# A change to a kernel

A Trainium2 kernel in raw Bass. Each change is traced through the code before it is run; then its result is given, and at the end why.

## The inputs

The reference program's inputs, by name, type and shape:

~~~text
L0_attn_x: float32 [2, 1024, 256]
L0_attn_Wqk: float32 [256, 256]
L0_attn_bqk: float32 [256]
L0_attn_Wv: float32 [256, 256]
L0_attn_bv: float32 [256]
L0_attn_Wu: float32 [256, 256]
L0_attn_bu: float32 [256]
L0_attn_Wo: float32 [256, 256]
L0_attn_bo: float32 [256]
L0_attn_ln_g: float32 [256]
L0_attn_ln_b: float32 [256]
L0_ffn_gate_w: float32 [8, 256]
L0_ffn_w1: float32 [8, 512, 256]
L0_ffn_w2: float32 [8, 256, 512]
L0_ffn_w3: float32 [8, 512, 256]
~~~

## The kernel

This version passes the check below. Parts that the changes do not touch are left out, as marked.

~~~python
# ... lines 1 to 3 stand in the diff
F32 = mybir.dt.float32
F16 = mybir.dt.float16
I32 = mybir.dt.int32
ALU = mybir.AluOpType
ACT = mybir.ActivationFunctionType
AX = mybir.AxisListType
P = 128
D = 256
KD = D // P
TOKENS = 2048
BATCHES = 2
TT = TOKENS // P
TB = TT // BATCHES
NP = TT // 2
HD = 16
E = 8
I = 512
IC = I // P
TOPK = 2
ST = TOPK * TOKENS // P + E - 1
PADS = ST - TOPK * TOKENS // P
WCOLS = 2 * KD * I + IC * D
W1, W3, W2 = 0, KD * I, 2 * KD * I
ROW = D + 2
# ... lines 28 to 34 stand in the diff
NEWTON = 3
RSQRT_OPS = 2 + 3 * NEWTON
def build(nc, x, wattn, wexp, params, bias_rows, out):
    ctx = ExitStack()
    with ctx:
        def sb(name, shape, dt=F32):
            return ctx.enter_context(nc.sbuf_tensor(name, shape, dt))
        def psum(name):
            return ctx.enter_context(nc.psum_tensor(name, [P, 512], F32))
        def sem(name):
            return ctx.enter_context(nc.semaphore(name))
        def view(base, start, shape, dt=F32):
            n = 1
            for s in shape:
                n *= s
            words = n if dt != F16 else n // 2
            v = base[:, start:start + words]
            if dt != F32:
                v = v.bitcast(dt)
            if len(shape) == 2:
                v = v.rearrange("p (a b) -> p a b", b=shape[1])
            if len(shape) == 3:
                v = v.rearrange("p (a b c) -> p a b c", b=shape[1], c=shape[2])
            return v
        w16 = sb("w16", [P, E, 2, WCOLS], F16)
        stage = sb("stage", [P, 2 * WCOLS])
        attn32 = w16[:, E - 1, :, :].rearrange("p h c -> p (h c)").bitcast(F32)[:, 0:KD * AC]
        wa16 = sb("wa16", [P, 2, KD * AC], F16)
        area = sb("area", [P, TT * D])
        xrow = sb("xrow", [P, TT, ROW])
        xT = sb("xT", [P, 2 * KD, TOKENS], F16)
# ... lines 66 to 72 stand in the diff
        strict = sb("strict", [P, P], F16)
        ones = sb("ones", [P, P], F16)
        kv_mask = sb("kv_mask", [P, P])
        rev = sb("rev", [P, E])
        before = sb("before", [P, E, E])
        step128 = sb("step128", [P, TT])
        tile_no = sb("tile_no", [P, ST])
        pad_no = sb("pad_no", [P, PADS])
        stats = sb("stats", [P, TT, 6])
        mv = sb("mv", [P, TT, 2])
# ... lines 83 to 96 stand in the diff
        uT = view(area, 0, [KD, 2 * P])
        n32 = view(area, 512, [2, D])
        n16 = view(area, 1024, [2, 2 * D], F16)
        yT = view(area, 1536, [KD, 2 * P])
# ... lines 101 to 105 left out
        rstd2 = view(area, 3608, [2])
        xg = [view(stage, 256 * r, [2 * KD, P], F16) for r in range(4)]
        meta = [view(stage, 1024 + 4 * r, [2]) for r in range(4)]
        s32 = [view(stage, 1040 + 512 * r, [I]) for r in range(2)]
# ... lines 110 to 115 stand in the diff
        ps_a, ps_b = bank[0:2], bank[2:4]
        ps_y = bank[4:6]
        ps_c0, ps_c1 = bank[6], bank[7]
        slots = nc.dram_tensor("slots", [ST * P, ROW], F32, kind="Internal").ap()
        x_first = sem("x_first")
        x_rest = sem("x_rest")
        attn_loaded = sem("attn_loaded")
        bias_loaded = sem("bias_loaded")
        stage0_loaded = sem("stage0_loaded")
        stage_loaded = sem("stage_loaded")
# ... lines 126 to 142 stand in the diff
        gexp_ready = sem("gexp_ready")
        mask_ready = sem("mask_ready")
        ranks_done = sem("ranks_done")
        gate_ready = sem("gate_ready")
        slot_ready = sem("slot_ready")
        scattered1 = sem("scattered1")
        gate2_placed = sem("gate2_placed")
# ... lines 150 to 156 stand in the diff
        kvl_ready = sem("kvl_ready")
        kT_done = [sem(f"kT_done{r}") for r in range(2)]
        kv_mm = sem("kv_mm")
        kvm_ready = sem("kvm_ready")
# ... lines 161 to 166 stand in the diff
        h_ready = sem("h_ready")
        hh_ready = sem("hh_ready")
        hl_ready = sem("hl_ready")
        y_done = sem("y_done")
        y_ready = sem("y_ready")
        y_added = sem("y_added")
# ... lines 173 to 177 left out
        c_rstd = sem("c_rstd")
# ... lines 179 to 190 left out
        def wait(eng, semaphore, value):
            if not (isinstance(value, int) and value <= 0):
                eng.wait_ge(semaphore, value)
        def hold(eng, semaphore, value):
            eng.wait_ge(semaphore, value)
            eng.sem_inc(held, 1)
        x_tiles = x.rearrange("(t p) d -> p t d", p=P)
# ... lines 198 to 200 left out
        xrow16 = xrow[:, :, 0:D].bitcast(F16)
        def loops(make):
            make(0, 0)
            return [(1, NP // BATCHES, 0), (NP // BATCHES, NP, 1)]
        block = ctx.enter_context(nc.Block())
# ... lines 206 to 220 stand in the diff
                    sp.dma_start_transpose(xT[:, :, bass.ds(t * P, P)],
# ... lines 222 to 228 stand in the diff
            sp.dma_start(out[TOKENS:TOKENS + P, :], padrow[:, 0:D]).then_inc(base_written, 16)
            def transpose_k(i, first):
                for r in range(2):
# ... lines 232 to 235 left out
                    sp.dma_start_transpose(kT[:, :, bass.ds(t * P, P)],
                                           kvrow[r][:, 0:2 * D]).then_inc(kT_done[r], 16)
            transpose_k(0, True)
            with sp.Fori(1, NP) as i:
# ... lines 240 to 262 stand in the diff
        def _(pool):
# ... lines 264 to 270 stand in the diff
            g.iota(rev[:], pattern=[[-1, E]], base=E, channel_multiplier=0,
                   allow_small_or_imprecise_dtypes=True).then_inc(pool_const, 1)
            g.iota(step128[:], pattern=[[P, TT]], base=0, channel_multiplier=0,
                   allow_small_or_imprecise_dtypes=True).then_inc(pool_const, 1)
            g.iota(tile_no[:], pattern=[[1, ST]], base=0, channel_multiplier=0,
                   allow_small_or_imprecise_dtypes=True).then_inc(pool_const, 1)
            g.iota(pad_no[:], pattern=[[P, PADS]], base=0, channel_multiplier=1,
                   allow_small_or_imprecise_dtypes=True).then_inc(pool_const, 1)
            g.iota(xrow[:, :, D:D + 1].bitcast(I32), pattern=[[P, TT], [0, 1]], base=0,
                   channel_multiplier=1).then_inc(pool_const, 1)
            pool.wait_ge(pool_const, 11)
            g.affine_select(out=ident[:], in_=ident[:], compare_op=ALU.not_equal, fill=1.0, base=0,
                            pattern=[[-1, P]], channel_multiplier=1).then_inc(pool_const, 1)
            g.affine_select(out=strict[:], in_=strict[:], compare_op=ALU.is_gt, fill=0.0, base=0,
                            pattern=[[1, P]], channel_multiplier=-1).then_inc(pool_const, 1)
            g.affine_select(out=before[:], in_=before[:], compare_op=ALU.is_gt, fill=0.0, base=0,
                            pattern=[[1, E], [-1, E]], channel_multiplier=0).then_inc(pool_const, 1)
            blocks = kv_mask[:, :].rearrange("p (g d) -> p g d", d=HD)
            g.affine_select(out=blocks, in_=blocks, compare_op=ALU.is_ge, fill=0.0, base=0,
                            pattern=[[-HD, P // HD], [0, HD]], channel_multiplier=1).then_inc(pool_const, 1)
            g.iota(padrow[:, D:D + 1].bitcast(I32), pattern=[[0, 1]], base=TOKENS,
                   channel_multiplier=1).then_inc(pool_const, 1)
            pool.wait_ge(pool_const, 16)
            g.affine_select(out=blocks, in_=blocks, compare_op=ALU.is_ge, fill=0.0, base=HD - 1,
                            pattern=[[HD, P // HD], [0, HD]], channel_multiplier=-1).then_inc(consts_ready, 1)
            with pool.Fori(0, TT) as t:
# ... lines 297 to 302 stand in the diff
            pool.wait_ge(xl_ready, TT)
            pool.wait_ge(gate_ready, 2)
# ... lines 305 to 309 left out
            g.tensor_copy(xrow[:, :, D + 1:D + 2], gate2[:].unsqueeze(2)).then_inc(gate2_placed, 1)
# ... lines 311 to 318 left out
            def add_attention(p):
                hold(pool, fin_ready, p + 1)
                g.dma_start(out_pairs[:, bass.ds(p, 1), :, :].rearrange("p a j d -> p (a j) d"), fin,
                            accum_op=ALU.add).then_inc(fin_added, 16)
# ... lines 323 to 328 left out
            for lo, hi, b in loops(step):
                with pool.Fori(lo, hi) as p:
                    step(p, b)
            for t in range(4 * NP, ST):
                add_expert(t, t % 4, t % 2)
# ... lines 334 to 386 stand in the diff
            def kv_halves(b):
# ... lines 388 to 415 stand in the diff
            def u_gates(p):
                act.wait_ge(u_done, p + 1)
                wait(act, z_ready, p)
                for c in range(KD):
                    a.activation(uT[:, c, :], ps_c0[:, c * 2 * P:(c + 1) * 2 * P], ACT.Silu,
                                 bias=par[:, 0, c:c + 1], scale=1.0 / SCALE).then_inc(uT_ready, 1)
            def n_hi(p):
                act.wait_ge(n_ready, 2 * (p + 1))
                wait(act, nT_done, p)
                a.activation(n16[:, :, 0:D], n32, ACT.Copy).then_inc(nh_ready, 1)
            def y_norm(p):
                act.wait_ge(nT_done, p + 1)
                wait(act, z_ready, p)
                for c in range(KD):
                    a.activation(yT[:, c, :], ps_c0[:, c * 2 * P:(c + 1) * 2 * P], ACT.Identity,
                                 bias=par[:, 2, c:c + 1], scale=par[:, 1, c:c + 1]).then_inc(yT_ready, 1)
            def z_hi(p):
                act.wait_ge(z_ready, p + 1)
                wait(act, f_done, p)
                a.activation(z16[:, 0, :], z32, ACT.Copy).then_inc(zh_ready, 1)
# ... lines 436 to 457 stand in the diff
                with act.Fori(lo, hi) as p:
# ... lines 459 to 472 stand in the diff
                    n[0] = n[0] + 1
                    instruction.then_inc(done, 1)
                    dve.wait_ge(done, n[0])
                link(v.tensor_scalar(ve, var, eps, None, ALU.add))
                link(v.tensor_scalar(y.bitcast(I32), ve.bitcast(I32), -0.5, float(0x5f3759df),
                                     ALU.mult, ALU.add))
                for _ in range(NEWTON):
# ... lines 480 to 520 stand in the diff
                for s in shape:
                    n *= s
                at[0] += n
# ... lines 524 to 530 left out
            first, second, i1, i2, gap, ge1 = [tmp([TT]) for _ in range(6)]
            slotf = tmp([TOPK, TT])
            total, tiles, base, end, rows, freed = [tmp([E]) for _ in range(6)]
# ... lines 534 to 539 left out
            def per_tile(u):
                return u.unsqueeze(2).broadcast_to([P, TT, E])
# ... lines 542 to 548 stand in the diff
            chain(v.tensor_tensor(hit1, sc, per_tile(first), ALU.is_equal))
            chain(v.tensor_tensor(pick, hit1, per_expert(rev[:]), ALU.mult))
            chain(v.tensor_reduce(i1, pick, AX.X, ALU.max))
# ... lines 552 to 558 stand in the diff
            chain(v.tensor_tensor(hit2, per_expert(rev[:]), per_tile(i2), ALU.is_equal))
            v.tensor_tensor(m16[:], hit1, hit2, ALU.add).then_inc(mask_ready, 1)
            dve.wait_ge(gexp_ready, 1)
            chain(v.tensor_scalar(ge1, gate2[:], SCALE, SCALE, ALU.mult, ALU.add))
            chain(v.reciprocal(gap, ge1))
            v.tensor_copy(xrow[:, :, D + 1:D + 2], gap.unsqueeze(2)).then_inc(gate_ready, 1)
            v.tensor_tensor(gate2[:], gate2[:], gap, ALU.mult).then_inc(gate_ready, 1)
# ... lines 566 to 578 left out
            v.tensor_copy(slot[:], slotf).then_inc(slot_ready, 1)
# ... lines 580 to 586 left out
            v.tensor_tensor(padslot[:], padn, pad_no[:], ALU.add).then_inc(slot_ready, 1)
            chain(v.tensor_tensor(end, base, tiles, ALU.add))
            chain(v.tensor_tensor(expf, end[:, 0:E - 1].unsqueeze(1).broadcast_to([P, ST, E - 1]),
# ... lines 590 to 617 stand in the diff
            def kv_halves(b):
                dve.wait_ge(kv_mm, TB * (b + 1))
                for c in range(KD):
                    v.tensor_tensor(kvm[:, c, :], ps_kv[c][:, 0:P], kv_mask[:], ALU.mult
                                    ).then_inc(kvm_ready, 1)
# ... lines 623 to 635 stand in the diff
                dve.wait_ge(s_ready, t + 1)
                wait(dve, hh_ready, t - 1)
                v.scalar_tensor_tensor(h32[r2], ps_b[r2][:], 1.0 / SCALE, s32[r2],
                                       ALU.mult, ALU.mult).then_inc(h_ready, 1)
            def h_lo(t, r2):
                dve.wait_ge(hh_ready, t + 1)
                v.tensor_tensor(h16[r2][:, 1, :], h32[r2], h16[r2][:, 0, :], ALU.subtract
                                ).then_inc(hl_ready, 1)
            def center(p):
                dve.wait_ge(o_done, p + 1)
                for j in range(2):
                    v.bn_stats(stats2[:, j, :], ps_c1[:, j * D:(j + 1) * D]).then_inc(c_stats, 1)
                for j in range(2):
                    hold(dve, c_stats, 2 * p + j + 1)
# ... lines 650 to 656 stand in the diff
            def n_lo(p):
                dve.wait_ge(nh_ready, p + 1)
                v.tensor_tensor(n16[:, :, D:2 * D], n32, n16[:, :, 0:D], ALU.subtract
                                ).then_inc(nl_ready, 1)
            def z_mul(p):
                dve.wait_ge(yT_ready, 2 * (p + 1))
                dve.wait_ge(uT_ready, 2 * (p + 1))
                v.tensor_tensor(z32, yT[:, :, :].rearrange("p c t -> p (c t)"),
                                uT[:, :, :].rearrange("p c t -> p (c t)"), ALU.mult).then_inc(z_ready, 1)
            def z_lo(p):
                dve.wait_ge(zh_ready, p + 1)
                v.tensor_tensor(z16[:, 1, :], z32, z16[:, 0, :], ALU.subtract).then_inc(zl_ready, 1)
# ... lines 669 to 674 left out
            def step(p, b):
# ... lines 676 to 685 left out
                h_mul(t + 3, 1)
# ... lines 687 to 693 stand in the diff
                with dve.Fori(lo, hi) as p:
                    step(p, b)
            for t in range(4 * NP, ST):
# ... lines 697 to 699 left out
        def _(pe):
# ... lines 701 to 713 stand in the diff
            pe.wait_ge(mask_ready, 1)
            mm(ps_route[:, 0:TT * E], strict[:], m16[:, :, :].rearrange("p t e -> p (t e)"),
# ... lines 716 to 719 left out
            for s in range(TT):
                last = mm(ps_route[:, TT * E:TT * E + E], ones[:], m16[:, s, :],
# ... lines 722 to 733 stand in the diff
                for c in range(KD):
                    for n, (w, d) in enumerate(PASSES):
                        last = mm(ps_kv[c][:, 0:P], kvrow[r][:, w * D + c * P:w * D + (c + 1) * P],
# ... lines 737 to 742 stand in the diff
                qv(2 * i0 + 1, 1)
# ... lines 744 to 750 left out
                    kv(2 * i, 0, False, False)
# ... lines 752 to 779 stand in the diff
            def u_proj(p):
                wait(pe, yT_ready, 2 * p)
                for c in range(KD):
                    for k in range(KD):
                        at = k * AC + WU + c * P
                        for n, (w, d) in enumerate(PASSES):
                            last = mm(ps_c0[:, c * 2 * P:(c + 1) * 2 * P], wa16[:, w, at:at + P],
                                      xT[:, KD * d + k, bass.ds(p * 2 * P, 2 * P)],
                                      start=(k == 0 and n == 0), stop=(k == KD - 1 and n == 2))
                last.then_inc(u_done, 1)
            def q_kv(p, b):
                wait(pe, fin_ready, p)
# ... lines 792 to 799 left out
            def turn(p):
                pe.wait_ge(nl_ready, p + 1)
                pe.wait_ge(uT_ready, 2 * (p + 1))
                for c in range(KD):
                    for j in range(2):
                        for w in range(2):
                            last = mm(ps_c0[:, c * 2 * P + j * P:c * 2 * P + (j + 1) * P],
                                      n16[:, j, w * D + c * P:w * D + (c + 1) * P], ident[:],
                                      start=(w == 0), stop=(w == 1))
                last.then_inc(nT_done, 1)
            def project(p):
                pe.wait_ge(zl_ready, p + 1)
                for j in range(2):
                    for c in range(KD):
                        at = c * AC + WO
                        for n, (w, d) in enumerate(PASSES):
                            last = mm(ps_c1[:, j * D:(j + 1) * D],
                                      z16[:, d, c * 2 * P + j * P:c * 2 * P + (j + 1) * P],
                                      wa16[:, w, at:at + D],
                                      start=(c == 0 and n == 0), stop=(c == KD - 1 and n == 2))
# ... lines 820 to 852 stand in the diff
    from concourse.bass_utils import run_bass_kernel_spmd
# ... lines 854 to 857 left out
    rows = [get("ffn_gate_w").T, get("attn_Wu"), get("attn_Wqk"), get("attn_Wv"), get("attn_Wo")]
    wattn = np.concatenate(rows, axis=1).reshape(KD, P, AC).transpose(1, 0, 2).reshape(P, KD * AC)
# ... lines 860 to 862 left out
    wexp = np.concatenate([chunks(get("ffn_w1").transpose(0, 2, 1)), chunks(get("ffn_w3").transpose(0, 2, 1)),
                           chunks(get("ffn_w2").transpose(0, 2, 1))], axis=2)
    params = np.stack([get(n).reshape(KD, P).T for n in ("attn_bu", "attn_ln_g", "attn_ln_b")], axis=1)
    bias_rows = np.concatenate([get("attn_bqk"), get("attn_bv"), get("attn_bo")])
# ... lines 867 to 876 left out
~~~

## The check

Each version is built for the chip and then run in the instruction-level simulator with its race detector on. The run must end, and the outputs must be finite and agree with the reference within bounds. A version can fail by a data race, a semaphore race, a deadlock, NaN or inf, wrong values, a read of memory that it has not written, or a refusal by the build. The simulator fills memory that was never written with NaN and refuses most reads of bytes that still belong to an earlier tile.

## Change 1, to the kernel above

~~~diff
--- before.py
+++ after.py
@@ -1,3 +1,4 @@
+import math
 from contextlib import ExitStack
 import concourse.bass as bass
 from concourse import mybir
@@ -28,7 +29,9 @@
 AC = E + 4 * D
 GATE, WU, WQ, WO = 0, E, E + D, E + 3 * D
 SCALE = 64.0
-KV_SCALE = 1.0 / 64.0
+K_SCALE = SCALE
+V_SCALE = 2.0 * SCALE
+KV_SCALE = 1.0 / K_SCALE
 EPS = 1e-5
 BIG = 1e30
 CH = 4
@@ -66,7 +69,8 @@
         kT = sb("kT", [P, 2 * KD, TOKENS], F16)
         xn32 = kT[:, :, :].rearrange("p c t -> p (c t)").bitcast(F32).rearrange("p (t d) -> p t d", d=D)
         padrow = sb("padrow", [P, ROW])
-        qv_bias = sb("qv_bias", [P, 2 * D])
+        qv_bias = sb("qv_bias", [1, 2 * D])
+        qv_bias16 = sb("qv_bias16", [1, 2, 2 * D], F16)
         o_bias = sb("o_bias", [P, D])
         par = sb("par", [P, 3, KD])
         ident = sb("ident", [P, P], F16)
@@ -83,14 +87,16 @@
         rstd = sb("rstd", [P, TT])
         m16 = sb("m16", [P, TT, E], F16)
         slot = sb("slot", [P, TOPK, TT], I32)
+        gap_in = sb("gap_in", [P, TT])
         gate2 = sb("gate2", [P, TT])
+        warm = sb("warm", [P, 1])
         padslot = sb("padslot", [P, PADS], I32)
         tile_expert = sb("tile_expert", [P, ST], I32)
         kv16 = sb("kv16", [P, BATCHES, 2, KD * P], F16)
         kvm = sb("kvm", [P, KD, P])
-        minus1 = sb("minus1", [P, 1])
-        newton = sb("newton", [P, 2, CH])
-        qv0 = [view(area, 512 * r, [2 * D]) for r in range(2)]
+        log_scale = sb("log_scale", [P, 1])
+        newton = sb("newton", [P, 2, TT])
+        shift = sb("shift", [P, TT])
         eth = [view(area, 1024 + 512 * r, [2 * D]) for r in range(2)]
         kv32 = [view(area, 2048 + 512 * r, [2 * D]) for r in range(2)]
         kvrow = [view(area, 3072 + 512 * r, [4 * D], F16) for r in range(2)]
@@ -110,6 +116,7 @@
         h32 = [view(stage, 2064 + 512 * r, [I]) for r in range(2)]
         h16 = [view(stage, 3088 + 512 * r, [2, I], F16) for r in range(2)]
         ysb = [view(stage, 4112 + 256 * r, [D]) for r in range(2)]
+        hT = [view(stage, 4624 + 512 * r, [2 * IC, P], F16) for r in range(2)]
         bank = [psum(f"bank{i}") for i in range(8)]
         ps_gate, ps_route = bank[0], bank[1]
         ps_qv, ps_kv = bank[2:4], bank[4:6]
@@ -126,17 +133,23 @@
         pool_const = sem("pool_const")
         consts_ready = sem("consts_ready")
         bias_ready = sem("bias_ready")
+        bias_hi = sem("bias_hi")
+        bias_lo = sem("bias_lo")
+        warm_done = sem("warm_done")
         attn_hi = sem("attn_hi")
         attn_lo = sem("attn_lo")
         w_hi = sem("w_hi")
+        w_scaled = sem("w_scaled")
+        w_lo_pool = sem("w_lo_pool")
         w_lo = sem("w_lo")
+        shift_ready = sem("shift_ready")
         st_done = sem("st_done")
         mv_done = sem("mv_done")
         rstd_done = sem("rstd_done")
         xn_ready = sem("xn_ready")
         xh_ready = sem("xh_ready")
         xl_ready = sem("xl_ready")
-        xT_done = [sem(f"xT_done{r}") for r in range(2)]
+        xT_done = [sem(f"xT_done{r}") for r in range(CH)]
         scores_done = sem("scores_done")
         route_step = sem("route_step")
         gap_ready = sem("gap_ready")
@@ -150,7 +163,6 @@
         scattered2 = sem("scattered2")
         base_written = sem("base_written")
         qv_done = sem("qv_done")
-        qv_taken = sem("qv_taken")
         exps_ready = sem("exps_ready")
         kv32_ready = sem("kv32_ready")
         kvh_ready = sem("kvh_ready")
@@ -161,6 +173,8 @@
         kv_hi = sem("kv_hi")
         kv_ready = sem("kv_ready")
         xg_loaded = [sem(f"xg_loaded{r}") for r in range(4)]
+        meta_loaded = [sem(f"meta_loaded{r}") for r in range(4)]
+        hT_done = [sem(f"hT_done{r}") for r in range(2)]
         a_done = sem("a_done")
         b_done = sem("b_done")
         s_ready = sem("s_ready")
@@ -206,15 +220,16 @@
         @block.sync
         def _(sp):
             sp.dma_start(view(area, 0, [CH, D]), x_tiles[:, 0:CH, :]).then_inc(x_first, 16)
-            for c in range(1, TT // CH):
-                sp.dma_start(view(area, c * CH * D, [CH, D]),
-                             x_tiles[:, c * CH:(c + 1) * CH, :]).then_inc(x_rest, 16)
+            sp.dma_start(view(area, CH * D, [TT - CH, D]), x_tiles[:, CH:TT, :]).then_inc(x_rest, 16)
+            sp.dma_start(attn32, wattn).then_inc(attn_loaded, 16)
+            sp.dma_start(qv_bias[:], bias_rows[0:2 * D].unsqueeze(0)).then_inc(bias_loaded, 16)
             sp.dma_start(par[:], params).then_inc(bias_loaded, 16)
-            sp.dma_start(qv_bias[:], bias_rows[0:2 * D].partition_broadcast(P)).then_inc(bias_loaded, 16)
             sp.dma_start(o_bias[:], bias_rows[2 * D:3 * D].partition_broadcast(P)).then_inc(bias_loaded, 16)
+            sp.dma_start(stage[:, 0:WCOLS], wexp[0]).then_inc(stage0_loaded, 16)
+            sp.dma_start(stage[:, WCOLS:2 * WCOLS], wexp[1]).then_inc(stage_loaded, 16)
             def transpose_x(i, first):
-                for r in range(2):
-                    t = 2 * i + r
+                for r in range(CH):
+                    t = CH * i + r
                     if not first:
                         hold(sp, xT_done[r], 16 * i)
                     hold(sp, xl_ready, t + 1)
@@ -222,7 +237,7 @@
                                            xrow16[:, bass.ds(t, 1), :].rearrange("p a c -> p (a c)")
                                            ).then_inc(xT_done[r], 16)
             transpose_x(0, True)
-            with sp.Fori(1, NP) as i:
+            with sp.Fori(1, TT // CH) as i:
                 transpose_x(i, False)
             sp.dma_start(out[0:TOKENS, :], x).then_inc(base_written, 16)
             sp.wait_ge(consts_ready, 1)
@@ -240,23 +255,36 @@
                 transpose_k(i, False)
             sp.wait_ge(scattered1, 16 * (TT + PADS))
             sp.wait_ge(scattered2, 16 * TT)
-            sp.wait_ge(w_lo, E)
-            def load_slots(t, r, first):
+            sp.wait_ge(w_lo_pool, 2)
+            sp.wait_ge(w_lo, E - 2)
+            def load_x(t, r, first=False):
                 if not first:
                     hold(sp, b_done, t - 3)
-                    hold(sp, y_added, 16 * (t - 3))
                 sp.dma_start_transpose(
                     xg[r], slots16[bass.ds(t, 1), :, 0:2 * D].rearrange("a p c -> (a p) c")
                 ).then_inc(xg_loaded[r], 16)
+            def slot_step(t, r, first=False, more=True):
+                r2 = r % 2
+                hold(sp, hl_ready, t + 1)
+                if not (first and r < 2):
+                    hold(sp, y_done, t - 1)
+                sp.dma_start_transpose(hT[r2], h16[r2][:, :, :].rearrange("p h i -> p (h i)")
+                                       ).then_inc(hT_done[r2], 16)
+                if more:
+                    load_x(t + 3, (r + 3) % 4, first and r == 0)
+                if not first:
+                    hold(sp, y_added, 16 * (t - 3))
                 sp.dma_start(meta[r], slot_tiles[:, bass.ds(t, 1), D:ROW].rearrange("p a c -> p (a c)")
-                             ).then_inc(xg_loaded[r], 16)
+                             ).then_inc(meta_loaded[r], 16)
+            for r in range(3):
+                load_x(r, r, True)
             for r in range(4):
-                load_slots(r, r, True)
+                slot_step(r, r, first=True)
             with sp.Fori(1, NP) as i:
                 for r in range(4):
-                    load_slots(4 * i + r, r, False)
+                    slot_step(4 * i + r, r)
             for t in range(4 * NP, ST):
-                load_slots(t, t % 4, False)
+                slot_step(t, t % 4, more=t + 3 < ST)
             sp.wait_ge(y_added, 16 * ST)
             sp.wait_ge(fin_added, 16 * NP)
         @block.gpsimd
@@ -264,7 +292,7 @@
             g = nc.gpsimd
             g.memset(ident[:], 0.0).then_inc(pool_const, 1)
             g.memset(strict[:], 1.0).then_inc(pool_const, 1)
-            g.memset(kv_mask[:], 0.5 * KV_SCALE).then_inc(pool_const, 1)
+            g.memset(kv_mask[:], KV_SCALE / (K_SCALE * V_SCALE)).then_inc(pool_const, 1)
             g.memset(before[:], 1.0).then_inc(pool_const, 1)
             g.memset(padrow[:], 0.0).then_inc(pool_const, 1)
             g.memset(ones[:], 1.0).then_inc(pool_const, 1)
@@ -297,6 +325,10 @@
                 pool.wait_ge(xh_ready, t + 1)
                 g.tensor_tensor(xrow16[:, bass.ds(t, 1), D:2 * D], xn32[:, bass.ds(t, 1), :],
                                 xrow16[:, bass.ds(t, 1), 0:D], ALU.subtract).then_inc(xl_ready, 1)
+            for e in range(2):
+                pool.wait_ge(w_scaled, e + 1)
+                g.tensor_tensor(w16[:, e, 1, :], stage[:, e * WCOLS:(e + 1) * WCOLS], w16[:, e, 0, :],
+                                ALU.subtract).then_inc(w_lo_pool, 1)
             def scatter(index, row):
                 return g.indirect_dma_start(slots, bass.IndirectOffsetOnAxis(ap=index, axis=0), row, None)
             pool.wait_ge(slot_ready, 3)
@@ -334,53 +366,72 @@
         @block.scalar
         def _(act):
             a = nc.scalar
-            act.dma_start(attn32, wattn).then_inc(attn_loaded, 16)
-            act.dma_start(stage[:, 0:WCOLS], wexp[0]).then_inc(stage0_loaded, 16)
-            act.dma_start(stage[:, WCOLS:2 * WCOLS], wexp[1]).then_inc(stage_loaded, 16)
-            def expert_hi(e):
-                if isinstance(e, int) and e == 0:
-                    act.wait_ge(stage0_loaded, 16)
-                else:
-                    act.wait_ge(stage_loaded, 16 * e)
+            act.wait_ge(bias_ready, 1)
+            a.activation(warm[:], log_scale[:], ACT.Exp).then_inc(warm_done, 1)
+            def rows(t):
+                a.activation(xn32[:, bass.ds(t, 1), :].rearrange("p a d -> p (a d)"),
+                             area[:, bass.ds(t * D, D)], ACT.Identity, bias=shift[:, bass.ds(t, 1)],
+                             scale=rstd[:, bass.ds(t, 1)]).then_inc(xn_ready, 1)
+                act.wait_ge(xn_ready, t + 1)
+                a.activation(xrow16[:, bass.ds(t, 1), 0:D], xn32[:, bass.ds(t, 1), :],
+                             ACT.Copy).then_inc(xh_ready, 1)
+            act.wait_ge(shift_ready, 1)
+            with act.Fori(0, CH) as t:
+                rows(t)
+            act.wait_ge(attn_loaded, 16)
+            a.activation(wa16[:, 0, :], attn32, ACT.Copy, scale=SCALE).then_inc(attn_hi, 1)
+            act.wait_ge(shift_ready, 2)
+            with act.Fori(CH, TT) as t:
+                rows(t)
+            act.wait_ge(bias_ready, 3)
+            a.activation(qv_bias16[:, 0, :], qv_bias[:], ACT.Copy).then_inc(bias_hi, 1)
+            def hi(e):
                 a.activation(w16[:, bass.ds(e, 1), 0, :].rearrange("p a c -> p (a c)"),
                              stage[:, bass.ds((e % 2) * WCOLS, WCOLS)], ACT.Copy,
                              scale=SCALE).then_inc(w_hi, 1)
+            def hi_and_scaled(e):
+                hi(e)
+                act.wait_ge(w_hi, e + 1)
+                half = stage[:, e * WCOLS:(e + 1) * WCOLS]
+                a.activation(half, half, ACT.Copy, scale=SCALE).then_inc(w_scaled, 1)
             def load_expert(e):
-                act.wait_ge(w_hi, e - 1)
-                act.wait_ge(w_lo, e - 1)
                 act.dma_start(stage[:, bass.ds((e % 2) * WCOLS, WCOLS)],
                               wexp[bass.ds(e, 1), :, :].rearrange("a p c -> (a p) c")
                               ).then_inc(stage_loaded, 16)
-            def rows_hi(t):
-                act.wait_ge(xn_ready, t + 1)
-                a.activation(xrow16[:, bass.ds(t, 1), 0:D], xn32[:, bass.ds(t, 1), :],
-                             ACT.Copy).then_inc(xh_ready, 1)
-            with act.Fori(0, CH) as t:
-                rows_hi(t)
-            act.wait_ge(attn_loaded, 16)
-            a.activation(wa16[:, 0, :], attn32, ACT.Copy, scale=SCALE).then_inc(attn_hi, 1)
-            with act.Fori(CH, TT) as t:
-                rows_hi(t)
-            expert_hi(0)
+            act.wait_ge(stage0_loaded, 16)
+            hi_and_scaled(0)
             act.wait_ge(gap_ready, 1)
-            a.activation(gate2[:], rstd[:], ACT.Exp).then_inc(gexp_ready, 1)
-            def heads(i, first, expert):
+            a.activation(gate2[:], gap_in[:], ACT.Exp).then_inc(gexp_ready, 1)
+            act.wait_ge(stage_loaded, 16)
+            hi_and_scaled(1)
+            act.wait_ge(w_lo_pool, 1)
+            load_expert(2)
+            def heads(i, first=False, expert=False, load=False):
                 for r in range(2):
                     t = 2 * i + r
-                    act.wait_ge(qv_taken, t + 1)
-                    a.activation(eth[r][:, 0:D], qv0[r][:, 0:D], ACT.Exp, bias=minus1[:, 0:1]
-                                 ).then_inc(exps_ready, 1)
-                    a.activation(eth[r][:, D:2 * D], qv0[r][:, D:2 * D], ACT.Tanh, scale=0.5
+                    act.wait_ge(qv_done, t + 1)
+                    a.activation(eth[r][:, 0:D], ps_qv[r][:, 0:D], ACT.Exp, bias=log_scale[:, 0:1],
+                                 scale=1.0 / SCALE).then_inc(exps_ready, 1)
+                    a.activation(eth[r][:, D:2 * D], ps_qv[r][:, D:2 * D], ACT.Tanh, scale=0.5 / SCALE
                                  ).then_inc(exps_ready, 1)
                 if expert:
-                    expert_hi(i + 1)
+                    e = i + 2
+                    act.wait_ge(stage_loaded, 16 * e)
+                    if load:
+                        if first:
+                            act.wait_ge(w_lo_pool, 2)
+                        else:
+                            act.wait_ge(w_lo, i)
+                            act.wait_ge(w_hi, i + 1)
+                        load_expert(e + 1)
+                    hi(e)
                 for r in range(2):
                     t = 2 * i + r
                     act.wait_ge(kv32_ready, 2 * (t + 1))
                     if not first:
                         act.wait_ge(kv_mm, t - 1)
                         act.wait_ge(kT_done[r], 16 * i)
-                    a.activation(kvrow[r][:, 0:D], kv32[r][:, 0:D], ACT.Copy, bias=-1.0
+                    a.activation(kvrow[r][:, 0:D], kv32[r][:, 0:D], ACT.Copy, bias=-SCALE
                                  ).then_inc(kvh_ready, 1)
                     a.activation(kvrow[r][:, 2 * D:3 * D], kv32[r][:, D:2 * D], ACT.Copy
                                  ).then_inc(kvh_ready, 1)
@@ -388,28 +439,27 @@
                 act.wait_ge(kvm_ready, 2 * (b + 1))
                 a.activation(kv16[:, b, 0, :], kvm[:, :, :].rearrange("p c d -> p (c d)"), ACT.Copy
                              ).then_inc(kv_hi, 1)
-            heads(0, True, True)
-            load_expert(2)
+            act.wait_ge(slot_ready, 3)
+            heads(0, first=True, expert=True, load=True)
             with act.Fori(1, NP // 2) as i:
-                heads(i, False, True)
-                load_expert(i + 2)
+                heads(i, expert=True, load=True)
             kv_halves(0)
-            with act.Fori(NP // 2, NP - 2) as i:
-                heads(i, False, True)
-                load_expert(i + 2)
-            heads(NP - 2, False, True)
-            heads(NP - 1, False, False)
+            heads(4, expert=True, load=True)
+            heads(5, expert=True)
+            with act.Fori(6, NP) as i:
+                heads(i)
             kv_halves(1)
             def silu(t, r2):
                 act.wait_ge(a_done, t + 1)
                 wait(act, h_ready, t - 1)
                 a.activation(s32[r2], ps_a[r2][:], ACT.Silu, scale=1.0 / SCALE).then_inc(s_ready, 1)
-            def h_hi(t, r2):
+            def h_hi(t, r2, visit2):
                 act.wait_ge(h_ready, t + 1)
-                wait(act, y_done, t - 1)
+                wait(act, hT_done[r2], 16 * visit2)
                 a.activation(h16[r2][:, 0, :], h32[r2], ACT.Copy).then_inc(hh_ready, 1)
-            def y_out(t, r, r2):
+            def y_out(t, r, r2, visit):
                 act.wait_ge(y_done, t + 1)
+                act.wait_ge(meta_loaded[r], 16 * (visit + 1))
                 wait(act, y_added, 16 * (t - 1))
                 a.activation(ysb[r2], ps_y[r2][:, 0:D], ACT.Copy, scale=meta[r][:, 1:2]
                              ).then_inc(y_ready, 1)
@@ -436,22 +486,25 @@
             def step(p, b):
                 t = 4 * p
                 silu(t, 0)
-                h_hi(t, 0)
+                h_hi(t, 0, 2 * p)
                 u_gates(p)
+                if not (isinstance(p, int) and p == 0):
+                    y_out(t - 2, 2, 0, p - 1)
                 silu(t + 1, 1)
                 n_hi(p)
-                h_hi(t + 1, 1)
-                y_out(t, 0, 0)
+                h_hi(t + 1, 1, 2 * p)
+                if not (isinstance(p, int) and p == 0):
+                    y_out(t - 1, 3, 1, p - 1)
                 silu(t + 2, 0)
-                h_hi(t + 2, 0)
-                y_out(t + 1, 1, 1)
+                h_hi(t + 2, 0, 2 * p + 1)
+                y_out(t, 0, 0, p)
                 y_norm(p)
                 silu(t + 3, 1)
                 z_hi(p)
-                h_hi(t + 3, 1)
-                y_out(t + 2, 2, 0)
-                y_out(t + 3, 3, 1)
-            act.wait_ge(w_lo, E)
+                h_hi(t + 3, 1, 2 * p + 1)
+                y_out(t + 1, 1, 1, p)
+            act.wait_ge(w_lo_pool, 2)
+            act.wait_ge(w_lo, E - 2)
             act.wait_ge(kT_done[0], 16 * NP)
             act.wait_ge(kT_done[1], 16 * NP)
             for lo, hi, b in loops(step):
@@ -459,14 +512,14 @@
                     step(p, b)
             for t in range(4 * NP, ST):
                 silu(t, t % 2)
-                h_hi(t, t % 2)
-                if t > 4 * NP:
-                    y_out(t - 1, (t - 1) % 4, (t - 1) % 2)
-            y_out(ST - 1, (ST - 1) % 4, (ST - 1) % 2)
+                h_hi(t, t % 2, t // 2)
+                y_out(t - 2, (t - 2) % 4, t % 2, (t - 2) // 4)
+            for t in range(ST - 2, ST):
+                y_out(t, t % 4, t % 2, t // 4)
         @block.vector
         def _(dve):
             v = nc.vector
-            v.memset(minus1[:], -1.0).then_inc(bias_ready, 1)
+            v.memset(log_scale[:], math.log(SCALE) - 1.0).then_inc(bias_ready, 1)
             def rsqrt(y, var, ve, sq, eps, done, call):
                 n = [RSQRT_OPS * call]
                 def link(instruction):
@@ -480,41 +533,35 @@
                     link(v.tensor_tensor(sq, y, y, ALU.mult))
                     link(v.scalar_tensor_tensor(sq, sq, -0.5, ve, ALU.mult, ALU.mult))
                     link(v.scalar_tensor_tensor(y, sq, 1.5, y, ALU.add, ALU.mult))
-            def norm(c):
-                for k in range(CH):
-                    v.bn_stats(stats[:, bass.ds(CH * c + k, 1), :].rearrange("p a s -> p (a s)"),
-                               area[:, bass.ds((CH * c + k) * D, D)]).then_inc(st_done, 1)
-                for k in range(CH):
-                    dve.wait_ge(st_done, CH * c + k + 1)
-                    v.bn_aggr(mv[:, bass.ds(CH * c + k, 1), :].rearrange("p a s -> p (a s)"),
-                              stats[:, bass.ds(CH * c + k, 1), :].rearrange("p a s -> p (a s)")
-                              ).then_inc(mv_done, 1)
-                dve.wait_ge(mv_done, CH * (c + 1))
-                rsqrt(rstd[:, bass.ds(CH * c, CH)], mv[:, bass.ds(CH * c, CH), 1:2].rearrange("p t a -> p (t a)"),
-                      newton[:, 0, :], newton[:, 1, :], EPS, rstd_done, c)
-                for k in range(CH):
-                    v.tensor_scalar(xn32[:, bass.ds(CH * c + k, 1), :].rearrange("p a d -> p (a d)"),
-                                    area[:, bass.ds((CH * c + k) * D, D)],
-                                    mv[:, bass.ds(CH * c + k, 1), 0:1].rearrange("p a d -> p (a d)"),
-                                    rstd[:, bass.ds(CH * c + k, 1)],
-                                    ALU.subtract, ALU.mult).then_inc(xn_ready, 1)
+            def norm(t0, n, call):
+                for t in range(t0, t0 + n):
+                    v.bn_stats(stats[:, t, :], area[:, t * D:(t + 1) * D]).then_inc(st_done, 1)
+                for t in range(t0, t0 + n):
+                    dve.wait_ge(st_done, t + 1)
+                    v.bn_aggr(mv[:, t, :], stats[:, t, :]).then_inc(mv_done, 1)
+                dve.wait_ge(mv_done, t0 + n)
+                rsqrt(rstd[:, t0:t0 + n], mv[:, t0:t0 + n, 1:2].rearrange("p t a -> p (t a)"),
+                      newton[:, 0, t0:t0 + n], newton[:, 1, t0:t0 + n], EPS, rstd_done, call)
+                v.scalar_tensor_tensor(shift[:, t0:t0 + n], mv[:, t0:t0 + n, 0:1].rearrange("p t a -> p (t a)"),
+                                       -1.0, rstd[:, t0:t0 + n], ALU.mult, ALU.mult).then_inc(shift_ready, 1)
             dve.wait_ge(x_first, 16)
-            norm(0)
+            norm(0, CH, 0)
+            dve.wait_ge(x_rest, 16)
+            norm(CH, TT - CH, 1)
             dve.wait_ge(attn_hi, 1)
             v.scalar_tensor_tensor(wa16[:, 1, :], attn32, SCALE, wa16[:, 0, :], ALU.mult, ALU.subtract
                                    ).then_inc(attn_lo, 1)
-            dve.wait_ge(x_rest, 16 * (TT // CH - 1))
-            for c in range(1, TT // CH):
-                norm(c)
             dve.wait_ge(bias_loaded, 48)
-            v.tensor_scalar(qv_bias[:, 0:D], qv_bias[:, 0:D], 1.0, None, ALU.add).then_inc(bias_ready, 1)
+            v.tensor_scalar(qv_bias[:, 0:D], qv_bias[:, 0:D], SCALE, SCALE, ALU.mult, ALU.add).then_inc(bias_ready, 1)
+            v.tensor_scalar(qv_bias[:, D:2 * D], qv_bias[:, D:2 * D], SCALE, None, ALU.mult).then_inc(bias_ready, 1)
+            dve.wait_ge(bias_hi, 1)
+            v.tensor_tensor(qv_bias16[:, 1, :], qv_bias[:], qv_bias16[:, 0, :], ALU.subtract).then_inc(bias_lo, 1)
             def expert_lo(e):
                 dve.wait_ge(w_hi, e + 1)
                 v.scalar_tensor_tensor(w16[:, bass.ds(e, 1), 1, :].rearrange("p a c -> p (a c)"),
                                        stage[:, bass.ds((e % 2) * WCOLS, WCOLS)], SCALE,
                                        w16[:, bass.ds(e, 1), 0, :].rearrange("p a c -> p (a c)"),
                                        ALU.mult, ALU.subtract).then_inc(w_lo, 1)
-            expert_lo(0)
             at = [0]
             def tmp(shape):
                 n = 1
@@ -542,7 +589,7 @@
             def per_expert(u):
                 return u.unsqueeze(1).broadcast_to([P, TT, E])
             dve.wait_ge(consts_ready, 1)
-            dve.wait_ge(scores_done, NP)
+            dve.wait_ge(scores_done, TT // CH)
             chain(v.tensor_scalar(sc, ps_gate[:, 0:TT * E].rearrange("p (t e) -> p t e", e=E),
                                   1.0 / SCALE, None, ALU.mult))
             chain(v.tensor_reduce(first, sc, AX.X, ALU.max))
@@ -552,7 +599,7 @@
             chain(v.tensor_tensor(hit1, per_expert(rev[:]), per_tile(i1), ALU.is_equal))
             chain(v.scalar_tensor_tensor(sc2, hit1, -BIG, sc, ALU.mult, ALU.add))
             chain(v.tensor_reduce(second, sc2, AX.X, ALU.max))
-            v.tensor_tensor(rstd[:], second, first, ALU.subtract).then_inc(gap_ready, 1)
+            v.tensor_tensor(gap_in[:], second, first, ALU.subtract).then_inc(gap_ready, 1)
             chain(v.tensor_tensor(hit2, sc2, per_tile(second), ALU.is_equal))
             chain(v.tensor_tensor(pick, hit2, per_expert(rev[:]), ALU.mult))
             chain(v.tensor_reduce(i2, pick, AX.X, ALU.max))
@@ -590,28 +637,21 @@
                                   tile_no[:].unsqueeze(2).broadcast_to([P, ST, E - 1]), ALU.is_le))
             chain(v.tensor_reduce(expn, expf, AX.X, ALU.add))
             v.tensor_copy(tile_expert[:], expn).then_inc(slot_ready, 1)
-            dve.wait_ge(bias_ready, 2)
             dve.wait_ge(slot_ready, 3)
-            def heads(i, first, expert):
-                for r in range(2):
-                    t = 2 * i + r
-                    dve.wait_ge(qv_done, t + 1)
-                    v.scalar_tensor_tensor(qv0[r], ps_qv[r][:], 1.0 / SCALE, qv_bias[:],
-                                           ALU.mult, ALU.add).then_inc(qv_taken, 1)
+            def heads(i, expert=False):
                 for r in range(2):
                     t = 2 * i + r
                     dve.wait_ge(exps_ready, 2 * (t + 1))
-                    dve.wait_ge(qv_taken, t + 1)
-                    v.scalar_tensor_tensor(kv32[r][:, 0:D], eth[r][:, 0:D], 1.0, qv0[r][:, 0:D],
+                    v.scalar_tensor_tensor(kv32[r][:, 0:D], eth[r][:, 0:D], SCALE, ps_qv[r][:, 0:D],
                                            ALU.min, ALU.max).then_inc(kv32_ready, 1)
                     v.scalar_tensor_tensor(kv32[r][:, D:2 * D], eth[r][:, D:2 * D], 1.0,
-                                           qv0[r][:, D:2 * D], ALU.add, ALU.mult).then_inc(kv32_ready, 1)
+                                           ps_qv[r][:, D:2 * D], ALU.add, ALU.mult).then_inc(kv32_ready, 1)
                 if expert:
-                    expert_lo(i + 1)
+                    expert_lo(i + 2)
                 for r in range(2):
                     t = 2 * i + r
                     dve.wait_ge(kvh_ready, 2 * (t + 1))
-                    v.scalar_tensor_tensor(kvrow[r][:, D:2 * D], kv32[r][:, 0:D], -1.0,
+                    v.scalar_tensor_tensor(kvrow[r][:, D:2 * D], kv32[r][:, 0:D], -SCALE,
                                            kvrow[r][:, 0:D], ALU.add, ALU.subtract).then_inc(kvl_ready, 1)
                     v.tensor_tensor(kvrow[r][:, 3 * D:4 * D], kv32[r][:, D:2 * D],
                                     kvrow[r][:, 2 * D:3 * D], ALU.subtract).then_inc(kvl_ready, 1)
@@ -623,13 +663,13 @@
                 dve.wait_ge(kv_hi, b + 1)
                 v.tensor_tensor(kv16[:, b, 1, :], kvm[:, :, :].rearrange("p c d -> p (c d)"),
                                 kv16[:, b, 0, :], ALU.subtract).then_inc(kv_ready, 1)
-            heads(0, True, True)
-            with dve.Fori(1, NP // 2) as i:
-                heads(i, False, True)
+            with dve.Fori(0, NP // 2) as i:
+                heads(i, expert=True)
             kv_halves(0)
-            with dve.Fori(NP // 2, NP - 1) as i:
-                heads(i, False, True)
-            heads(NP - 1, False, False)
+            with dve.Fori(NP // 2, NP - 2) as i:
+                heads(i, expert=True)
+            with dve.Fori(NP - 2, NP) as i:
+                heads(i)
             kv_halves(1)
             def h_mul(t, r2):
                 dve.wait_ge(b_done, t + 1)
@@ -650,7 +690,7 @@
                     v.bn_aggr(mv2[:, j, :], stats2[:, j, :]).then_inc(c_mv, 1)
                 dve.wait_ge(c_mv, 2 * p + 2)
                 rsqrt(rstd2, mv2[:, :, 1:2].rearrange("p t a -> p (t a)"), newton[:, 0, 0:2],
-                      newton[:, 1, 0:2], EPS * KV_SCALE * KV_SCALE, c_rstd, p)
+                      newton[:, 1, 0:2], EPS, c_rstd, p)
                 for j in range(2):
                     v.tensor_scalar(n32[:, j, :], ps_c1[:, j * D:(j + 1) * D], mv2[:, j, 0:1],
                                     rstd2[:, j:j + 1], ALU.subtract, ALU.mult).then_inc(n_ready, 1)
@@ -687,7 +727,8 @@
                 z_lo(p)
                 h_lo(t + 3, 1)
                 finish(p)
-            dve.wait_ge(w_lo, E)
+            dve.wait_ge(w_lo_pool, 2)
+            dve.wait_ge(w_lo, E - 2)
             dve.wait_ge(kT_done[0], 16 * NP)
             dve.wait_ge(kT_done[1], 16 * NP)
             for lo, hi, b in loops(step):
@@ -701,13 +742,13 @@
             mm = nc.tensor.matmul
             PASSES = ((0, 0), (0, 1), (1, 0))
             pe.wait_ge(attn_lo, 1)
-            with pe.Fori(0, NP) as i:
-                for r in range(2):
+            with pe.Fori(0, TT // CH) as i:
+                for r in range(CH):
                     pe.wait_ge(xT_done[r], 16 * (i + 1))
                     for k in range(KD):
                         for n, (w, d) in enumerate(PASSES):
-                            last = mm(ps_gate[:, bass.ds((2 * i + r) * E, E)],
-                                      xT[:, KD * d + k, bass.ds((2 * i + r) * P, P)],
+                            last = mm(ps_gate[:, bass.ds((CH * i + r) * E, E)],
+                                      xT[:, KD * d + k, bass.ds((CH * i + r) * P, P)],
                                       wa16[:, w, k * AC + GATE:k * AC + GATE + E],
                                       start=(k == 0 and n == 0), stop=(k == KD - 1 and n == 2))
                 last.then_inc(scores_done, 1)
@@ -722,12 +763,13 @@
                           start=(s == 0), stop=(s == TT - 1))
             last.then_inc(ranks_done, 1)
             def qv(t, r):
-                wait(pe, qv_taken, t - 1)
+                wait(pe, kv32_ready, 2 * (t - 1))
+                for n in range(2):
+                    mm(ps_qv[r][:], ones[0:1, :], qv_bias16[:, n, :], start=(n == 0), stop=False)
                 for k in range(KD):
                     for n, (w, d) in enumerate(PASSES):
                         last = mm(ps_qv[r][:], xT[:, KD * d + k, bass.ds(t * P, P)],
-                                  wa16[:, w, k * AC + WQ:k * AC + WQ + 2 * D],
-                                  start=(k == 0 and n == 0), stop=(k == KD - 1 and n == 2))
+                                  wa16[:, w, k * AC + WQ:k * AC + WQ + 2 * D], start=False, stop=(k == KD - 1 and n == 2))
                 last.then_inc(qv_done, 1)
             def kv(t, r, start, stop):
                 pe.wait_ge(kvl_ready, 2 * (t + 1))
@@ -737,6 +779,7 @@
                                   kvrow[r][:, (2 + d) * D + c * P:(2 + d) * D + (c + 1) * P],
                                   start=(start and n == 0), stop=(stop and n == 2), skip_group_check=True)
                 last.then_inc(kv_mm, 1)
+            pe.wait_ge(bias_lo, 1)
             def batch(b):
                 i0 = b * NP // 2
                 qv(2 * i0, 0)
@@ -752,28 +795,28 @@
                 kv(2 * (i0 + NP // 2) - 1, 1, False, True)
             batch(0)
             batch(1)
+            def expert_of(t):
+                return pe.value_load(tile_expert[0:1, bass.ds(t, 1)], min_val=0, max_val=E - 1)
             def hidden(t, r, r2, visit):
-                pe.wait_ge(xg_loaded[r], 32 * (visit + 1))
-                e = pe.value_load(tile_expert[0:1, bass.ds(t, 1)], min_val=0, max_val=E - 1)
+                e = expert_of(t)
+                pe.wait_ge(xg_loaded[r], 16 * (visit + 1))
                 for bank_, col, done, taken in ((ps_a[r2], W1, a_done, s_ready), (ps_b[r2], W3, b_done, h_ready)):
                     wait(pe, taken, t - 1)
-                    for c in range(IC):
-                        for k in range(KD):
-                            at = col + k * I + c * P
-                            for n, (w, d) in enumerate(PASSES):
-                                last = mm(bank_[:, c * P:(c + 1) * P],
-                                          w16[:, bass.ds(e, 1), w, at:at + P].rearrange("p a c -> p (a c)"),
-                                          xg[r][:, KD * d + k, :],
-                                          start=(k == 0 and n == 0), stop=(k == KD - 1 and n == 2))
+                    for k in range(KD):
+                        at = col + k * I
+                        for n, (w, d) in enumerate(PASSES):
+                            last = mm(bank_[:], xg[r][:, KD * d + k, :],
+                                      w16[:, bass.ds(e, 1), w, at:at + I].rearrange("p a c -> p (a c)"),
+                                      start=(k == 0 and n == 0), stop=(k == KD - 1 and n == 2))
                     last.then_inc(done, 1)
-                return e
-            def down(t, e, r2):
-                pe.wait_ge(hl_ready, t + 1)
+            def down(t, r2, visit2):
+                e = expert_of(t)
+                pe.wait_ge(hT_done[r2], 16 * (visit2 + 1))
                 wait(pe, y_ready, t - 1)
                 for c in range(IC):
                     at = W2 + c * D
                     for n, (w, d) in enumerate(PASSES):
-                        last = mm(ps_y[r2][:, 0:D], h16[r2][:, d, c * P:(c + 1) * P],
+                        last = mm(ps_y[r2][:, 0:D], hT[r2][:, IC * d + c, :],
                                   w16[:, bass.ds(e, 1), w, at:at + D].rearrange("p a c -> p (a c)"),
                                   start=(c == 0 and n == 0), stop=(c == IC - 1 and n == 2))
                 last.then_inc(y_done, 1)
@@ -820,33 +863,35 @@
                 last.then_inc(f_done, 1)
             def step(p, b):
                 t = 4 * p
-                e0 = hidden(t, 0, 0, p)
+                rest = not (isinstance(p, int) and p == 0)
+                hidden(t, 0, 0, p)
                 u_proj(p)
+                if rest:
+                    down(t - 2, 0, 2 * p - 1)
                 q_kv(p, b)
-                e1 = hidden(t + 1, 1, 1, p)
-                down(t, e0, 0)
-                e2 = hidden(t + 2, 2, 0, p)
-                down(t + 1, e1, 1)
+                hidden(t + 1, 1, 1, p)
+                if rest:
+                    down(t - 1, 1, 2 * p - 1)
+                hidden(t + 2, 2, 0, p)
+                down(t, 0, 2 * p)
                 turn(p)
-                e3 = hidden(t + 3, 3, 1, p)
-                down(t + 2, e2, 0)
+                hidden(t + 3, 3, 1, p)
+                down(t + 1, 1, 2 * p)
                 project(p)
-                down(t + 3, e3, 1)
             pe.wait_ge(slot_ready, 3)
-            pe.wait_ge(w_lo, E)
+            pe.wait_ge(w_lo_pool, 2)
+            pe.wait_ge(w_lo, E - 2)
             pe.wait_ge(kv_ready, BATCHES)
             pe.wait_ge(kT_done[0], 16 * NP)
             pe.wait_ge(kT_done[1], 16 * NP)
             for lo, hi, b in loops(step):
                 with pe.Fori(lo, hi) as p:
                     step(p, b)
-            before_e = None
             for t in range(4 * NP, ST):
-                e = hidden(t, t % 4, t % 2, t // 4)
-                if before_e is not None:
-                    down(t - 1, before_e, (t - 1) % 2)
-                before_e = e
-            down(ST - 1, before_e, (ST - 1) % 2)
+                hidden(t, t % 4, t % 2, t // 4)
+                down(t - 2, t % 2, (t - 2) // 2)
+            for t in range(ST - 2, ST):
+                down(t, t % 2, t // 2)
 def kernel(**inputs):
     import numpy as np
     import concourse.bacc as bacc
~~~

### Trace

1. The hunks in order.
 - Scales: K is carried times 64 and V times 128. `qv_bias` becomes one row, with an f16 pair `qv_bias16`.
 - New `gap_in`, `warm`, `log_scale`, `shift`; `newton` widens; `qv0` goes; `hT` is added in `stage`.
 - Semaphores: new `w_scaled`, `w_lo_pool`, `shift_ready`, `meta_loaded`, `hT_done` and bias semaphores; `xT_done` grows to four; `qv_taken` goes.
 - SP: takes the initial loads, transposes x by fours, and runs `load_x`/`slot_step`.
 - Pool: low halves of experts 0 and 1.
 - ACT: `rows`, `hi_and_scaled`, reordered `heads` and `step`.
 - DVE: `norm` in two calls, no PSUM evacuation of qv.
 - PE: bias by matmul, `hidden` with tokens on partitions, `down` from `hT`, delayed by two tiles.

2. Space. Bytes per partition: w16 98304, stage 24576, wa16 8256, area 16384, xrow 16512, xT and kT 32768, sum 196800. padrow 1032, both bias tiles 4096, o_bias 1024, par 24 give 202976. ident, strict, ones, kv_mask, rev, before, step128, tile_no, pad_no give 204792. stats, mv, rstd, m16, slot give 205752. gap_in, gate2, warm, padslot, tile_expert give 206068. kv16, kvm, log_scale, newton, shift give 209336. The Trainium skill's SBUF page puts the usable size near 208 KiB, 212992 bytes. About 3.6 KB remains, more than small rounding on the tiny tiles takes. `hT` ends at word 4624+1024=5648 of 6144, after `ysb` ends at 4624.

3. Normalisation. Does ACT read `rstd` or `shift` early? `rsqrt` links each op with a wait, calls 0 and 1 start at counts 0 and 11, and `shift_ready` follows. ACT waits 1 before tiles 0..3 and 2 before 4..15. Its f16 copy waits `xn_ready, t + 1`. ACT now reads x in `area`, where DVE temporaries may lie; DVE's first routing op waits `scores_done` 4, which follows every transpose, `xl_ready` and `xh_ready`. That closes the reuse.

4. Transposes of x. For i=0..3, t=4i+r; SP holds `xT_done[r]` at 16i and PE waits 16(i+1). PE increments `scores_done` four times, and DVE waits `TT // CH`=4. Counts agree.

5. Bias chain. `bias_ready` is 1 (log_scale), 2 (K half), 3 (V half); ACT waits 3, writes the high row, `bias_hi` releases DVE's low row, and PE waits `bias_lo`. Does it cycle with `attn_hi`? ACT gives that after tiles 0..3, needing only `shift_ready` 1; DVE has already issued both norms. It does not. The bias matmul is K=1: `ones[0:1, :]` against [1,512], one bank, start on n=0, all later passes start=False.

6. Arithmetic. PSUM holds 64(q+1) and 64v. Exp with bias ln64−1 and scale 1/64 gives 64·exp(q); min 64, max 64(q+1), then −64 gives 64·elu. Tanh gives 128·silu(v). `kv_mask` is 1/(64·64·128), so kvm is kv/64, and kT carries 64: the product is unscaled, matching plain `EPS`. The former factor 1/64 had `EPS * KV_SCALE * KV_SCALE`. Consistent.

7. Removed `qv_taken`. PE's qv(t) waits `kv32_ready, 2 * (t - 1)`: t=2 waits 2, tile 0's two DVE reads of the bank. DVE waited `exps_ready` 2(t+1), after both ACT reads, so ACT and DVE never read one bank together. Is `eth[r]` overwritten early? ACT's next write waits `qv_done`, behind that same PE wait. Closed. ACT's first `eth` write waits `slot_ready` 3, the last routing op, replacing the order that `qv_taken` carried.

8. Experts. Counts of `w_lo`: DVE i=0..5 handles e=2..7, six, and E−2=6. Loads: `stage_loaded` 16 for expert 1, then load 2 after `w_lo_pool` 1; heads(0) waits 32, then load 3 after `w_lo_pool` 2. At i=1 load 4 overwrites expert 2's half: `w_lo` 1 is required, but the w_hi wait is only i+1=2 where hi(2) is the third. Is hi(2) still reading? `expert_lo(2)` itself waited `w_hi` 3 before giving `w_lo` 1, so no. At i=4 load 7 waits `w_lo` 4, which is expert 5. heads(5) waits 112, seven loads. Only one load is outstanding at each wait.

9. Pool's low half waits `w_scaled`, which ACT gives after the in-place scale, itself after `w_hi`. Hence stage and the high half are complete. Pool needs only ACT's work before `slot_ready`, so ACT's wait on `w_lo_pool` 1 cannot cycle with it.

10. `hidden`: stationary xg [128,128], moving w16 at col+k·512, 512 columns, f32 in one bank; output rows are tokens. Transposing h16's 1024 columns puts chunk IC·d+c in `hT`, which `down` reads. Rows of y are tokens, as `meta` scales them.

11. Slot counts. Prior transposes of buffer r2: t=4p has 2p, t+2 has 2p+1, as `h_hi` waits. `down(t-2, 0, 2p-1)` waits 16·2p, correct. `hT` is rewritten after `y_done` t−1, so down(t−2) has read it. load_x(t+3) holds `b_done` t, so tile t−1 has left that xg. First trip: r=0 loads 3 unheld, r=1 loads 4 with `b_done` 1. Last: t=35 loads 38, and `more` stops there.

12. Coverage: step p does downs 4p−2..4p+1, p=7 ends at 29, the tail does 30..36, then 37 and 38. ACT's `y_out` follows the same list, and visits (t−2)//4 match.

13. Can SP stall? slot_step(t) needs h_lo(t), down(t−2), then y_added of t−4. ACT runs y_out(t−4) before h_hi(t−1); down(t−2) needs y_out(t−4) and hT(t−2). Each of these dependences points to an older tile or to an earlier stage of the same tile. PE places down(t−2) before q_kv(p), and that needs the previous step's h and y_out(t−4), which ACT also runs in the previous step. Pool's and part of DVE's step order are left out; late y_out(t+2), y_out(t+3) need only that finish(p) not require them within step p. Waits shown do not.

14. Meta reuse: slot_step(t) holds y_added 16(t−3), tile t−4 added; ACT waits `meta_loaded[r]` 16(visit+1). All crossbar transposes remain on SP, as the DMA page's single-stream condition wants.

15. Weighing: no fault is met. The riskiest access is the load over expert i+1's stage half with the loose `w_hi` wait, closed by `dve.wait_ge(w_hi, e + 1)` in `expert_lo`. The remaining doubt is step 13's unseen order and the space margin. A pass is expected.

Verdict before the run: it passes the check (chance of passing: 82 in 100).

### Result

The version passed the check.

## Why change 1 passed

A near version failed with a data race:

~~~text
RaceCondition: Single-core race (core 0)
WRITE(area) without proper synchronization with prior op READ(area) which is DVE instruction #81, but this WRITE is only synchronized with DVE instructions through #75.
Prior Instruction I-1531 : DVE TensorTensor wait:S[route_step]>=15 out=[dt.float32@area_set+1072:[[4096, 128], [1, 128]]] in=[dt.float32@area_set+1024:[[4096, 128], [1, 8], [0, 16]], dt.float32@step128_set:[[16, 128], [0, 8], [1, 16]]] op=AluOpType.is_gt  update:S[route_step]++1
[cut]
~~~

From that version to this one:

~~~diff
--- before.py
+++ after.py
@@ -440,4 +440,5 @@
                 a.activation(kv16[:, b, 0, :], kvm[:, :, :].rearrange("p c d -> p (c d)"), ACT.Copy
                              ).then_inc(kv_hi, 1)
+            act.wait_ge(slot_ready, 3)
             heads(0, first=True, expert=True, load=True)
             with act.Fori(1, NP // 2) as i:
~~~

The change removes `qv_taken`. In the passing kernel DVE gave it only after its own `dve.wait_ge(slot_ready, 3)`, and ACT's first write of `eth` waited on `qv_taken`. ACT now waits only on `qv_done` there, and PE can give that before DVE has finished the routing arithmetic.

That arithmetic keeps temporaries in `area`, and `eth[0]` is `view(area, 1024, ...)`, words 1024 to 1535. The printed `act.wait_ge(slot_ready, 3)` before `heads(0, first=True, ...)` restores the order. The third increment is `v.tensor_copy(tile_expert[:], expn).then_inc(slot_ready, 1)`, and the other two are the `slot` and `padslot` writes, so the earlier readers of the temporaries are finished.

The near version lacks exactly this line. Its message shows DVE #81, an `is_gt` against `step128`, reading eight words at `area` 1024, while a WRITE of `area` was ordered with DVE only through #75. The printed part of the message does not name the writer; it is likely ACT's Exp into `eth[0][:, 0:D]`. The rule, from the message and the code, is that a reuse of `area` must be ordered after the last reader on the other engine. The printed part of the message does not say which wait carried the order up to #75.

On a chip. No chip run of this version is shown, and a pass in the simulator leaves that open.

The trace in hindsight. The forecast was right. Step 7 decided it: ACT's first `eth` write waits `slot_ready` 3, "replacing the order that `qv_taken` carried"; the run without that line raced there. Step 15 ranked the stage reload as riskiest, which no run shows to be a danger.

Step 5 is false in "needing only `shift_ready` 1": ACT also waits `bias_ready` 1 and `attn_loaded` 16 before giving `attn_hi`; there is still no cycle.

Step 13 rested on Pool and DVE step lines left out; the pass settles its stall doubt and step 2's space margin for the simulator and build.

To carry over. When a change removes a semaphore between two engines, list every buffer it ordered besides the one it was named for, including views of reused scratch such as `area`, and find the printed wait that now orders each first write after the last reader.
